# DLRM tower: first-layer second half moved ahead of the pair products, and new pacing of the embedding gathers on the Pool queue

A Trainium2 kernel in raw Bass, reviewed for correctness before it was run.

## The reference

~~~python
import numpy as np
import jax
import jax.numpy as jnp
def _softmax(x, axis=-1):
    return jax.nn.softmax(x, axis=axis)
def _gelu(x):
    return jax.nn.gelu(x, approximate=True)
def _silu(x):
    return jax.nn.silu(x)
def _sigmoid(x):
    return jax.nn.sigmoid(x)
def _layernorm(x, axis=-1, eps=1e-05):
    m = jnp.mean(x, axis=axis, keepdims=True)
    v = jnp.var(x, axis=axis, keepdims=True)
    return (x - m) / jnp.sqrt(v + eps)
def _scatter_add(tgt, idx, src, axis=0):
    return tgt.at[idx].add(src)
def _segment_sum(src, seg, n):
    return jax.ops.segment_sum(src, seg, n)
kernel_name = 'mk_dlrm_tower_d1_rec_r8_2a03e6'
def setup_inputs(seed: int=0):
    np.random.seed(seed)
    _w = jnp.asarray
    def _rec_inputs():
        import jax
        import jax.numpy as jnp
        _tk = jax.random.key(seed)
        ids = jnp.stack([jax.random.randint(jax.random.fold_in(_tk, 200 + f), (2048,), 0, v, jnp.int32) for f, v in enumerate([1000, 1000, 125000, 1000, 12500, 1250, 1000, 12500, 1000, 1000, 1250, 1250, 1000, 1000, 1250, 1000, 1250, 1000, 1000, 1250, 1250, 12500, 1250, 1000, 12500, 1000])], axis=1)
        tbl_0 = 0.05 * jax.random.normal(jax.random.fold_in(_tk, 500 + 0), (1000, 128), jnp.float32)
        tbl_1 = 0.05 * jax.random.normal(jax.random.fold_in(_tk, 500 + 1), (1000, 128), jnp.float32)
        tbl_2 = 0.05 * jax.random.normal(jax.random.fold_in(_tk, 500 + 2), (125000, 128), jnp.float32)
        tbl_3 = 0.05 * jax.random.normal(jax.random.fold_in(_tk, 500 + 3), (1000, 128), jnp.float32)
        tbl_4 = 0.05 * jax.random.normal(jax.random.fold_in(_tk, 500 + 4), (12500, 128), jnp.float32)
        tbl_5 = 0.05 * jax.random.normal(jax.random.fold_in(_tk, 500 + 5), (1250, 128), jnp.float32)
        tbl_6 = 0.05 * jax.random.normal(jax.random.fold_in(_tk, 500 + 6), (1000, 128), jnp.float32)
        tbl_7 = 0.05 * jax.random.normal(jax.random.fold_in(_tk, 500 + 7), (12500, 128), jnp.float32)
        tbl_8 = 0.05 * jax.random.normal(jax.random.fold_in(_tk, 500 + 8), (1000, 128), jnp.float32)
        tbl_9 = 0.05 * jax.random.normal(jax.random.fold_in(_tk, 500 + 9), (1000, 128), jnp.float32)
        tbl_10 = 0.05 * jax.random.normal(jax.random.fold_in(_tk, 500 + 10), (1250, 128), jnp.float32)
        tbl_11 = 0.05 * jax.random.normal(jax.random.fold_in(_tk, 500 + 11), (1250, 128), jnp.float32)
        tbl_12 = 0.05 * jax.random.normal(jax.random.fold_in(_tk, 500 + 12), (1000, 128), jnp.float32)
        tbl_13 = 0.05 * jax.random.normal(jax.random.fold_in(_tk, 500 + 13), (1000, 128), jnp.float32)
        tbl_14 = 0.05 * jax.random.normal(jax.random.fold_in(_tk, 500 + 14), (1250, 128), jnp.float32)
        tbl_15 = 0.05 * jax.random.normal(jax.random.fold_in(_tk, 500 + 15), (1000, 128), jnp.float32)
        tbl_16 = 0.05 * jax.random.normal(jax.random.fold_in(_tk, 500 + 16), (1250, 128), jnp.float32)
        tbl_17 = 0.05 * jax.random.normal(jax.random.fold_in(_tk, 500 + 17), (1000, 128), jnp.float32)
        tbl_18 = 0.05 * jax.random.normal(jax.random.fold_in(_tk, 500 + 18), (1000, 128), jnp.float32)
        tbl_19 = 0.05 * jax.random.normal(jax.random.fold_in(_tk, 500 + 19), (1250, 128), jnp.float32)
        tbl_20 = 0.05 * jax.random.normal(jax.random.fold_in(_tk, 500 + 20), (1250, 128), jnp.float32)
        tbl_21 = 0.05 * jax.random.normal(jax.random.fold_in(_tk, 500 + 21), (12500, 128), jnp.float32)
        tbl_22 = 0.05 * jax.random.normal(jax.random.fold_in(_tk, 500 + 22), (1250, 128), jnp.float32)
        tbl_23 = 0.05 * jax.random.normal(jax.random.fold_in(_tk, 500 + 23), (1000, 128), jnp.float32)
        tbl_24 = 0.05 * jax.random.normal(jax.random.fold_in(_tk, 500 + 24), (12500, 128), jnp.float32)
        tbl_25 = 0.05 * jax.random.normal(jax.random.fold_in(_tk, 500 + 25), (1000, 128), jnp.float32)
        _rk = jax.random.fold_in(_tk, 7)
        r_dense_features = 7.22013e-05 + 1.00017 * jax.random.normal(jax.random.fold_in(_rk, 101), (2048, 128), jnp.float32)
        W_top1 = 0.0456912 * jax.random.normal(jax.random.fold_in(_tk, 801), (479, 512), jnp.float32)
        W_top2 = 0.0441942 * jax.random.normal(jax.random.fold_in(_tk, 802), (512, 256), jnp.float32)
        W_top3 = 0.0625 * jax.random.normal(jax.random.fold_in(_tk, 803), (256, 1), jnp.float32)
        b_top1 = jnp.zeros((512,), jnp.float32)
        b_top2 = jnp.zeros((256,), jnp.float32)
        return (r_dense_features, ids, tbl_0, tbl_1, tbl_2, tbl_3, tbl_4, tbl_5, tbl_6, tbl_7, tbl_8, tbl_9, tbl_10, tbl_11, tbl_12, tbl_13, tbl_14, tbl_15, tbl_16, tbl_17, tbl_18, tbl_19, tbl_20, tbl_21, tbl_22, tbl_23, tbl_24, tbl_25, W_top1, b_top1, W_top2, b_top2, W_top3)
    r_dense_features, ids, tbl_0, tbl_1, tbl_2, tbl_3, tbl_4, tbl_5, tbl_6, tbl_7, tbl_8, tbl_9, tbl_10, tbl_11, tbl_12, tbl_13, tbl_14, tbl_15, tbl_16, tbl_17, tbl_18, tbl_19, tbl_20, tbl_21, tbl_22, tbl_23, tbl_24, tbl_25, W_top1, b_top1, W_top2, b_top2, W_top3 = _rec_inputs()
    def _L0_rec_setup():
        import jax, jax.numpy as jnp
        import numpy as np
        FEATURE_NUM = 27
        key = jax.random.key(seed)
        k1, k2 = jax.random.split(key)
        B, N, D = (8192, FEATURE_NUM - 1, 128)
        dense_features = jax.random.normal(k1, (B, D), dtype=jnp.float32)
        sparse_features = jax.random.normal(k2, (B, N, D), dtype=jnp.float32)
        return {'dense_features': dense_features, 'sparse_features': sparse_features}
    _L0_rec_all = _L0_rec_setup()
    _L0_rec_in = {k: v for k, v in _L0_rec_all.items() if k in ()}
    del _L0_rec_all
    return {'r_dense_features': r_dense_features, 'ids': ids, 'tbl_0': tbl_0, 'tbl_1': tbl_1, 'tbl_2': tbl_2, 'tbl_3': tbl_3, 'tbl_4': tbl_4, 'tbl_5': tbl_5, 'tbl_6': tbl_6, 'tbl_7': tbl_7, 'tbl_8': tbl_8, 'tbl_9': tbl_9, 'tbl_10': tbl_10, 'tbl_11': tbl_11, 'tbl_12': tbl_12, 'tbl_13': tbl_13, 'tbl_14': tbl_14, 'tbl_15': tbl_15, 'tbl_16': tbl_16, 'tbl_17': tbl_17, 'tbl_18': tbl_18, 'tbl_19': tbl_19, 'tbl_20': tbl_20, 'tbl_21': tbl_21, 'tbl_22': tbl_22, 'tbl_23': tbl_23, 'tbl_24': tbl_24, 'tbl_25': tbl_25, 'W_top1': W_top1, 'b_top1': b_top1, 'W_top2': W_top2, 'b_top2': b_top2, 'W_top3': W_top3}
def reference(r_dense_features, ids, tbl_0, tbl_1, tbl_2, tbl_3, tbl_4, tbl_5, tbl_6, tbl_7, tbl_8, tbl_9, tbl_10, tbl_11, tbl_12, tbl_13, tbl_14, tbl_15, tbl_16, tbl_17, tbl_18, tbl_19, tbl_20, tbl_21, tbl_22, tbl_23, tbl_24, tbl_25, W_top1, b_top1, W_top2, b_top2, W_top3):
    import jax
    import jax.numpy as jnp
    def _L0_rec_ref(dense_features, sparse_features):
        import jax, jax.numpy as jnp
        import numpy as np
        FEATURE_NUM = 27
        combined = jnp.concatenate([dense_features[:, None, :], sparse_features], axis=1)
        interactions = jnp.einsum('bfd,bgd->bfg', combined, combined)
        iu, ju = jnp.triu_indices(FEATURE_NUM, k=1)
        return interactions[:, iu, ju]
    e = jnp.stack([tbl_0[ids[:, 0]], tbl_1[ids[:, 1]], tbl_2[ids[:, 2]], tbl_3[ids[:, 3]], tbl_4[ids[:, 4]], tbl_5[ids[:, 5]], tbl_6[ids[:, 6]], tbl_7[ids[:, 7]], tbl_8[ids[:, 8]], tbl_9[ids[:, 9]], tbl_10[ids[:, 10]], tbl_11[ids[:, 11]], tbl_12[ids[:, 12]], tbl_13[ids[:, 13]], tbl_14[ids[:, 14]], tbl_15[ids[:, 15]], tbl_16[ids[:, 16]], tbl_17[ids[:, 17]], tbl_18[ids[:, 18]], tbl_19[ids[:, 19]], tbl_20[ids[:, 20]], tbl_21[ids[:, 21]], tbl_22[ids[:, 22]], tbl_23[ids[:, 23]], tbl_24[ids[:, 24]], tbl_25[ids[:, 25]]], axis=1)
    z = _L0_rec_ref(r_dense_features, e)
    z = z.reshape(z.shape[0], -1)
    h = jnp.concatenate([z, r_dense_features], axis=1)
    h = jnp.maximum(h @ W_top1 + b_top1, 0.0)
    h = jnp.maximum(h @ W_top2 + b_top2, 0.0)
    y = h @ W_top3
    return y
_drawn_inputs = setup_inputs
def setup_inputs(seed=0):
    import zlib
    import numpy as np
    out = dict(_drawn_inputs(seed))
    spreads = {'b_top1': (0.0, 0.1), 'b_top2': (0.0, 0.1)}
    factors = {}
    for name, (base, spread) in spreads.items():
        noise = np.random.default_rng([zlib.crc32(name.encode()), seed]).standard_normal(out[name].shape)
        drawn = base * np.exp(spread * noise) if base else spread * noise
        out[name] = jnp.asarray(drawn.astype(out[name].dtype))
    for name, factor in factors.items():
        out[name] = (out[name] * factor).astype(out[name].dtype)
    return out
~~~

## The kernel before

This version passed the check below.

~~~python
import concourse.bass as bass
from concourse import mybir
from contextlib import ExitStack
NUM_HOT = 13
def dlrm_tower(nc, ids, dense, tables, ident, hot_ids, hot_tables, hot_rows, w1, b1, w2, b2, w3, out):
    fp32 = mybir.dt.float32
    fp32r = mybir.dt.float32r
    i16 = mybir.dt.int16
    i32 = mybir.dt.int32
    ALU = mybir.AluOpType
    ACT = mybir.ActivationFunctionType
    P = 128
    TILES = ids.shape[1]
    TURNS = TILES // 2
    NC = len(tables)
    NH = len(hot_tables)
    NR = NC + 1
    NF = NR + NH
    D = dense.shape[2]
    NJ = NF - 1
    HALF_K = 16
    SB = 2 * P
    HP_ROWS, HC = hot_rows.shape
    SLOTS = 3
    AHEAD = 4
    N1, N2 = w1.shape[1], w2.shape[1]
    C1, C2 = N1 // P, N2 // P
    PIECES, FILL = pair_pieces(NF)
    ZC = len(FILL)
    ZP = max(FILL)
    MOVED = 16 * len(PIECES)
    RELUS = C1 + C2
    GROUPS = [list(range(g, min(g + 4, NR))) for g in range(0, NR, 4)]
    NG = len(GROUPS)
    IDS_A = SLOTS
    HOT = [list(range(f, min(f + 2, NH))) for f in range(0, NH, 2)]
    assert NG == 4 and len(HOT) == 7 and C1 == 4 and C2 == 2
    TILE0 = [("hot", 0), ("hot", 1), ("rows", 0, 0), ("hot", 2), ("rows", 0, 1), ("rows", 0, 2), ("hot", 3),
             ("rows", 0, 3), ("hot", 4), ("hot", 5), ("hot", 6)]
    TILE1 = [("rows", 1, g) for g in range(NG)]
    UNITS = TILE0 + TILE1
    U = len(UNITS)
    BANKS = 3
    assert U % BANKS == 0
    STEPS = (TILE0[:7] + [("round_pairs",)] + TILE0[7:] + [("layer", "1a"), ("gram", 0)] + TILE1[:1]
             + [("layer", "1b")] + TILE1[1:3] + [("dense",)] + TILE1[3:] + [("layer", "2"), ("gram", 1), ("layer", "3")])
    ctx = ExitStack()
    with ctx:
        def sb(name, shape, dt=fp32):
            return ctx.enter_context(nc.sbuf_tensor(name, shape, dt))
        def sem(name):
            return ctx.enter_context(nc.semaphore(name))
        base = nc.sbuf_base
        lows = sb("lows", [P, NH * HC * D + (ZC + 1) * N1])
        hot_raw = lows[:, 0:NH * HC * D].rearrange("p (f c d) -> p f c d", f=NH, c=HC)
        w1_raw = lows[:, NH * HC * D:].rearrange("p (c n) -> p c n", n=N1)
        at = (base + 31) // 32 * 32
        hot_lo = nc.alloc_sbuf_tensor_at("hot_lo", [P, NH, HC, D], fp32r, offset=at)
        w1_lo = nc.alloc_sbuf_tensor_at("w1_lo", [P, ZC + 1, N1], fp32r, offset=at + NH * HC * D * 4)
        idx = sb("idx", [P, TILES, NC], i32)
        rows = sb("rows", [P, NR, D])
        feats = sb("feats", [D, 2, P, NF])
        dense_hi = sb("dense_hi", [D, SB], fp32r)
        dense_lo = sb("dense_lo", [D, SB], fp32r)
        gram = sb("gram", [P, NJ * P])
        pairs = sb("pairs", [P, ZC, SB])
        pairs_lo = pairs[:, :, :].bitcast(fp32r)
        pairs_hi = sb("pairs_hi", [P, ZC, SB], fp32r)
        h1 = sb("h1", [P, C1, SB])
        h2 = h1[:, 0:C2, :]
        ident_sb = sb("ident_sb", [P, P])
        w1_hi = sb("w1_hi", [P, ZC + 1, N1], fp32r)
        w2_sb = sb("w2_sb", [P, C1, N2])
        w3_sb = sb("w3_sb", [P, C2])
        b1_sb = sb("b1_sb", [P, C1])
        b2_sb = sb("b2_sb", [P, C2])
        hot_hi = sb("hot_hi", [P, NH, HC, D], fp32r)
        onehot = [sb(f"onehot{n}", [P, HC, SB], fp32r) for n in range(SLOTS)]
        hot_rows_sb = sb("hot_rows_sb", [P, HC])
        ids_b = sb("ids_b", [P, NH, SB], i16)
        y = gram[64:65, 0:TURNS * SB]
        psum = ctx.enter_context(nc.psum_tensor("psum", [P, 8, 512], fp32))
        FP, ROWS_P, GP, HP = (0, 1, 2), 3, (4, 5), (6, 7)
        LAST = (HP[0], FP[0], HP[1], FP[1])
        idx_in = sem("idx_in")
        dense_in = [sem(f"dense_in{t}") for t in range(2)]
        gathered = [[sem(f"gathered{t}_{g}") for g in range(NG)] for t in range(2)]
        raw_in = [sem(f"raw_in{f}") for f in range(NH)]
        ids_in = [sem(f"ids_in{n}") for n in range(2)]
        hot_rows_in = sem("hot_rows_in")
        ident_in = sem("ident_in")
        weights_in = sem("weights_in")
        raw_w1_in = sem("raw_w1_in")
        w1_rounded = sem("w1_rounded")
        w1_split = sem("w1_split")
        zeroed = sem("zeroed")
        pairs_rounded = sem("pairs_rounded")
        pairs_split = sem("pairs_split")
        dense_rounded = sem("dense_rounded")
        dense_split = sem("dense_split")
        hot_rounded = sem("hot_rounded")
        hot_split = sem("hot_split")
        row_numbers = sem("row_numbers")
        compared = sem("compared")
        hot_done = sem("hot_done")
        rows_done = sem("rows_done")
        feats_out = sem("feats_out")
        gram_done = [sem(f"gram_done{h}") for h in range(2)]
        gram_out = [sem(f"gram_out{h}") for h in range(2)]
        pairs_in = [sem(f"pairs_in{t}") for t in range(2)]
        mlp_a = sem("mlp_a")
        mlp_b = sem("mlp_b")
        relu_out = sem("relu_out")
        y_out = sem("y_out")
        stored = sem("stored")
        block = ctx.enter_context(nc.Block())
        def place(*unit):
            n = UNITS.index(unit)
            return n, FP[n % BANKS]
        def wait_feats(eng, s, *unit):
            eng.wait_ge(feats_out, U * s + place(*unit)[0] + 1)
        def wait_rows(eng, s, t, g):
            eng.wait_ge(rows_done, 2 * NG * s + NG * t + g + 1)
        def wait_rows_free(eng, s, t, g):
            if t == 1:
                wait_rows(eng, s, 0, g)
            elif s > 0:
                wait_rows(eng, s - 1, 1, g)
        def copy_gram(eng, copy, h, s, t, first):
            dst = gram[0:NJ, :].rearrange("i (j q h k) -> i j q h k", j=NJ, q=4, h=2)
            if t == 1:
                eng.wait_ge(pairs_in[0], MOVED * (s + 1))
            elif not first:
                eng.wait_ge(pairs_in[1], MOVED * s)
            eng.wait_ge(gram_done[h], 2 * s + t + 1)
            for q in range(4):
                copy(dst[:, :, q, h, :],
                     psum[32 * q:32 * q + NJ, GP[h], 0:HALF_K * NJ].rearrange(
                         "i (k j) -> i j k", j=NJ)).then_inc(gram_out[h], 1)
        def move_pairs(eng, t, pieces):
            for c, p0, n, j0, w in pieces:
                eng.dma_start(pairs[p0:p0 + n * w, c, t * P:(t + 1) * P],
                              gram[0:n, (j0 - 1) * P:(j0 - 1 + w) * P].rearrange(
                                  "i (j b) -> i j b", j=w)).then_inc(pairs_in[t], 16)
        LAST_HERE = PIECES[0::2]
        LAST_ACT = PIECES[1::2]
        @block.sync
        def _(sp):
            def load_ids(s, part):
                a, b = ((0, IDS_A), (IDS_A, NH))[part]
                if s > 0:
                    sp.wait_ge(compared, NH * (s - 1) + b)
                sp.dma_start(ids_b[:, a:b, :].rearrange("p f b -> p (f b)"),
                             hot_ids[s:s + 1, a * SB:b * SB].to_broadcast([P, (b - a) * SB])).then_inc(
                                 ids_in[part], 16)
            def load_dense(s, t):
                wait_rows_free(sp, s, t, 0)
                sp.dma_start(rows[:, 0, :], dense[2 * s + t, :, :]).then_inc(dense_in[t], 16)
            def wait_gram(s, t):
                if s == 0 and t == 0:
                    sp.wait_ge(zeroed, 1)
                elif t == 0:
                    sp.wait_ge(mlp_b, 2 * s - 1)
                for h in range(2):
                    sp.wait_ge(gram_out[h], 4 * (2 * s + t + 1))
            def load_table(f):
                src = hot_tables[f].rearrange("(p c) d -> p c d", c=HC)
                for a, b in ((0, 112), (112, HP_ROWS)):
                    sp.dma_start(hot_raw[a:b, f, :, :], src[a:b, :, :]).then_inc(raw_in[f], 16)
            sp.dma_start(hot_rows_sb[0:HP_ROWS, :], hot_rows).then_inc(hot_rows_in, 16)
            sp.dma_start(idx[:, :, :], ids).then_inc(idx_in, 16)
            sp.dma_start(ident_sb[:, :], ident).then_inc(ident_in, 16)
            load_ids(0, 0)
            load_table(0)
            load_table(1)
            load_table(2)
            load_dense(0, 0)
            load_table(3)
            load_ids(0, 1)
            for f in range(4, NH):
                load_table(f)
            sp.dma_start(w1_raw, w1.rearrange("(c p) n -> p c n", p=P)).then_inc(raw_w1_in, 16)
            sp.dma_start(w2_sb[:, :, :], w2.rearrange("(c p) n -> p c n", p=P)).then_inc(weights_in, 16)
            sp.dma_start(w3_sb[:, :], w3).then_inc(weights_in, 16)
            sp.dma_start(b1_sb[:, :], b1).then_inc(weights_in, 16)
            sp.dma_start(b2_sb[:, :], b2).then_inc(weights_in, 16)
            for s in range(TURNS):
                load_dense(s, 1)
                if s + 1 < TURNS:
                    load_ids(s + 1, 0)
                wait_gram(s, 0)
                move_pairs(sp, 0, PIECES)
                if s + 1 < TURNS:
                    load_ids(s + 1, 1)
                    load_dense(s + 1, 0)
                wait_gram(s, 1)
                move_pairs(sp, 1, PIECES if s + 1 < TURNS else LAST_HERE)
            sp.wait_ge(y_out, TURNS)
            sp.dma_start(out, y).then_inc(stored, 16)
            sp.wait_ge(stored, 16)
        @block.gpsimd
        def _(pool):
            pool.wait_ge(idx_in, 16)
            for s in range(TURNS):
                for t in range(2):
                    if s > 0 and t == 0:
                        pool.wait_ge(gram_done[1], 2 * s)
                    for g, features in enumerate(GROUPS):
                        wait_rows_free(pool, s, t, g)
                        for f in features:
                            if f > 0:
                                pool.indirect_dma_start(
                                    out=rows[:, f, :], out_offset=None, in_=tables[f - 1],
                                    in_offset=bass.IndirectOffsetOnAxis(ap=idx[:, 2 * s + t, f - 1:f], axis=0),
                                ).then_inc(gathered[t][g], 16)
        @block.vector
        def _(dve):
            def copy(o, x):
                return nc.vector.tensor_copy(o, x)
            def rest(f):
                dve.wait_ge(hot_rounded, f + 1)
                nc.vector.tensor_tensor(hot_lo[0:HP_ROWS, f, :, :].rearrange("p c d -> p (c d)"),
                                        hot_raw[0:HP_ROWS, f, :, :].rearrange("p c d -> p (c d)"),
                                        hot_hi[0:HP_ROWS, f, :, :].rearrange("p c d -> p (c d)").bitcast(fp32),
                                        ALU.subtract).then_inc(hot_split, 1)
            def compare(s, f, first):
                if f == 0 or f == IDS_A:
                    dve.wait_ge(ids_in[f // IDS_A], 16 * (s + 1))
                if f >= SLOTS:
                    dve.wait_ge(hot_done, NH * s + f - SLOTS + 1)
                elif not first:
                    dve.wait_ge(hot_done, NH * (s - 1) + (NH - 1 - (NH - 1 - f) % SLOTS) + 1)
                nc.vector.tensor_tensor(
                    onehot[f % SLOTS][0:HP_ROWS, :, :],
                    ids_b[0:HP_ROWS, f:f + 1, :].to_broadcast([HP_ROWS, HC, SB]),
                    psum[0:HP_ROWS, ROWS_P, 0:HC].rearrange("p (c o) -> p c o", o=1).to_broadcast(
                        [HP_ROWS, HC, SB]),
                    ALU.is_equal).then_inc(compared, 1)
            def rest_of_pairs(s):
                dve.wait_ge(pairs_rounded, s + 1)
                nc.vector.tensor_tensor(pairs_lo[0:ZP, :, :].rearrange("p c b -> p (c b)"),
                                        pairs[0:ZP, :, :].rearrange("p c b -> p (c b)"),
                                        pairs_hi[0:ZP, :, :].rearrange("p c b -> p (c b)").bitcast(fp32),
                                        ALU.subtract).then_inc(pairs_split, 1)
            def rest_of_dense(s):
                dve.wait_ge(dense_rounded, s + 1)
                nc.vector.tensor_tensor(dense_lo[:, :],
                                        feats[:, :, :, 0].rearrange("d t n -> d (t n)"),
                                        dense_hi[:, :].bitcast(fp32),
                                        ALU.subtract).then_inc(dense_split, 1)
            def turn(s, first, last):
                for f in range(SLOTS, NH):
                    compare(s, f, first)
                    if first:
                        rest(f)
                if first:
                    dve.wait_ge(w1_rounded, 1)
                    nc.vector.tensor_tensor(w1_lo[:, :, :].rearrange("p c n -> p (c n)"),
                                            w1_raw.rearrange("p c n -> p (c n)"),
                                            w1_hi[:, :, :].rearrange("p c n -> p (c n)").bitcast(fp32),
                                            ALU.subtract).then_inc(w1_split, 1)
                else:
                    rest_of_pairs(s - 1)
                if not last:
                    compare(s + 1, 0, False)
                copy_gram(dve, copy, 1, s, 0, first)
                if not last:
                    compare(s + 1, 1, False)
                    compare(s + 1, 2, False)
                rest_of_dense(s)
                copy_gram(dve, copy, 1, s, 1, first)
            nc.vector.memset(pairs[:, :, :], 0.0).then_inc(zeroed, 1)
            dve.wait_ge(row_numbers, 1)
            for f in range(SLOTS):
                compare(0, f, True)
                rest(f)
            turn(0, True, False)
            with dve.Fori(1, TURNS - 1) as s:
                turn(s, False, False)
            turn(TURNS - 1, False, True)
            rest_of_pairs(TURNS - 1)
        @block.scalar
        def _(act):
            def copy(o, x):
                return nc.scalar.activation(o, x, ACT.Copy)
            def round_hot(f):
                act.wait_ge(raw_in[f], 32)
                copy(hot_hi[0:HP_ROWS, f, :, :].rearrange("p c d -> p (c d)"),
                     hot_raw[0:HP_ROWS, f, :, :].rearrange("p c d -> p (c d)")).then_inc(hot_rounded, 1)
            def round_w1():
                act.wait_ge(raw_w1_in, 16)
                copy(w1_hi[:, :, :].rearrange("p c n -> p (c n)"),
                     w1_raw.rearrange("p c n -> p (c n)")).then_inc(w1_rounded, 1)
            def round_pairs(s):
                for t in range(2):
                    act.wait_ge(pairs_in[t], MOVED * (s + 1))
                copy(pairs_hi[0:ZP, :, :].rearrange("p c b -> p (c b)"),
                     pairs[0:ZP, :, :].rearrange("p c b -> p (c b)")).then_inc(pairs_rounded, 1)
            def copy_hot(s, u):
                n, bank = place("hot", u)
                a, w = HOT[u][0], len(HOT[u])
                act.wait_ge(hot_done, NH * s + a + w)
                copy(feats[:, :, :, NR + a:NR + a + w].rearrange("d t n f -> d (t n) f"),
                     psum[:, bank, 0:w * SB].rearrange("d (f n) -> d n f", f=w)).then_inc(feats_out, 1)
            def copy_rows(s, t, g, first):
                n, bank = place("rows", t, g)
                w = len(GROUPS[g])
                wait_rows(act, s, t, g)
                if g == 0 and not first:
                    act.wait_ge(dense_split, s)
                copy(feats[:, t, :, 4 * g:4 * g + w],
                     psum[:, bank, 0:w * P].rearrange("d (f n) -> d n f", f=w)).then_inc(feats_out, 1)
            def round_dense(s):
                for t in range(2):
                    wait_feats(act, s, "rows", t, 0)
                copy(dense_hi[:, :], feats[:, :, :, 0].rearrange("d t n -> d (t n)")).then_inc(dense_rounded, 1)
            def relu(dst, bias, bank, chunks):
                for n, c in enumerate(chunks):
                    nc.scalar.activation(dst[:, c, :], psum[:, bank, n * SB:(n + 1) * SB], ACT.Relu,
                                         bias=bias[:, c:c + 1]).then_inc(relu_out, 1)
            def last_layer1(s):
                for c in range(C1):
                    act.wait_ge((mlp_a, mlp_b)[c // 2], 2 * s + 1)
                    nc.scalar.activation(h1[:, c, :], psum[:, LAST[c], 0:SB], ACT.Relu,
                                         bias=b1_sb[:, c:c + 1]).then_inc(relu_out, 1)
            def layer1a(s):
                act.wait_ge(mlp_a, 2 * s + 1)
                relu(h1, b1_sb, HP[0], (0, 1))
            def layer1b(s):
                act.wait_ge(mlp_b, 2 * s + 1)
                relu(h1, b1_sb, HP[1], (2, 3))
            def layer2(s):
                act.wait_ge(mlp_a, 2 * s + 2)
                relu(h2, b2_sb, HP[0], (0, 1))
            def layer3(s):
                act.wait_ge(mlp_b, 2 * s + 2)
                copy(y[:, bass.ds(s * SB, SB)], psum[0:1, HP[1], 0:SB]).then_inc(y_out, 1)
            layers = {"1a": layer1a, "1b": layer1b, "2": layer2, "3": layer3}
            def turn(s, first):
                for kind, *n in STEPS:
                    if kind == "hot":
                        copy_hot(s, *n)
                        if first:
                            for f in (2 * n[0] + AHEAD, 2 * n[0] + AHEAD + 1):
                                if f < NH:
                                    round_hot(f)
                            if n[0] == len(HOT) - 1:
                                round_w1()
                    elif kind == "rows":
                        copy_rows(s, *n, first)
                    elif kind == "gram":
                        copy_gram(act, copy, 0, s, *n, first)
                    elif kind == "dense":
                        round_dense(s)
                    elif kind == "round_pairs" and not first:
                        round_pairs(s - 1)
                    elif kind == "layer" and not first:
                        layers[n[0]](s - 1)
            act.wait_ge(hot_rows_in, 16)
            copy(psum[0:HP_ROWS, ROWS_P, 0:HC], hot_rows_sb[0:HP_ROWS, :]).then_inc(row_numbers, 1)
            for f in range(AHEAD):
                round_hot(f)
            turn(0, True)
            act.wait_ge(weights_in, 16 * 4)
            with act.Fori(1, TURNS) as s:
                turn(s, False)
            for h in range(2):
                act.wait_ge(gram_out[h], 8 * TURNS)
            move_pairs(act, 1, LAST_ACT)
            round_pairs(TURNS - 1)
            last_layer1(TURNS - 1)
            layer2(TURNS - 1)
            layer3(TURNS - 1)
        @block.tensor
        def _(pe):
            def wait_bank(s, n):
                if not (isinstance(s, int) and U * s + n < BANKS):
                    pe.wait_ge(feats_out, U * s + n - BANKS + 1)
            def hot(s, u, first):
                n, bank = place("hot", u)
                wait_bank(s, n)
                for f in HOT[u]:
                    pe.wait_ge(compared, NH * s + f + 1)
                    for part in (hot_hi, hot_lo):
                        if first:
                            pe.wait_ge(hot_rounded if part is hot_hi else hot_split, f + 1)
                        for c in range(HC):
                            mm = nc.tensor.matmul(psum[:, bank, (f % 2) * SB:(f % 2 + 1) * SB],
                                                  part[0:HP_ROWS, f, c, :],
                                                  onehot[f % SLOTS][0:HP_ROWS, c, :],
                                                  start=(part is hot_hi and c == 0),
                                                  stop=(part is hot_lo and c == HC - 1))
                    mm.then_inc(hot_done, 1)
            def transposes(s, t, g):
                n, bank = place("rows", t, g)
                if g == 0:
                    pe.wait_ge(dense_in[t], 16 * (s + 1))
                pe.wait_ge(gathered[t][g], 16 * sum(f > 0 for f in GROUPS[g]) * (s + 1))
                wait_bank(s, n)
                for m, f in enumerate(GROUPS[g]):
                    mm = nc.tensor.transpose(psum[:, bank, m * P:(m + 1) * P], rows[:, f, :], ident_sb[:, :])
                mm.then_inc(rows_done, 1)
            def grams(s, t, first):
                wait_feats(pe, s, *(TILE0, TILE1)[t][-1])
                for h in range(2):
                    if not (first and t == 0):
                        pe.wait_ge(gram_out[h], 4 * (2 * s + t))
                    for k in range(HALF_K):
                        for q in range(4):
                            n = 32 * q + HALF_K * h + k
                            mm = nc.tensor.matmul(psum[32 * q:32 * q + NJ, GP[h], k * NJ:(k + 1) * NJ],
                                                  feats[:, t, n, 0:NJ], feats[:, t, n, 1:NF],
                                                  start=True, stop=True)
                    mm.then_inc(gram_done[h], 1)
            def layer1_piece(o, c, n):
                z = (n - 1) % (ZC + 1)
                if n == 0:
                    rows_in, x_hi, x_lo = D, dense_hi[:, :], dense_lo[:, :]
                else:
                    rows_in, x_hi, x_lo = FILL[z], pairs_hi[0:FILL[z], z, :], pairs_lo[0:FILL[z], z, :]
                w_hi, w_lo = (w[0:rows_in, z, c * P:(c + 1) * P] for w in (w1_hi, w1_lo))
                nc.tensor.matmul(o, w_hi, x_hi, start=(n == 0), stop=False)
                nc.tensor.matmul(o, w_hi, x_lo, start=False, stop=False)
                return nc.tensor.matmul(o, w_lo, x_hi, start=False, stop=(n == ZC))
            def layer1(half, done):
                for c in (2 * half, 2 * half + 1):
                    for n in range(ZC + 1):
                        mm = layer1_piece(psum[:, HP[half], (c % 2) * SB:(c % 2 + 1) * SB], c, n)
                mm.then_inc(done, 1)
            def last_layer1(s):
                pe.wait_ge(dense_split, s + 1)
                pe.wait_ge(relu_out, RELUS * s)
                pe.wait_ge(y_out, s)
                pe.wait_ge(feats_out, U * (s + 1))
                for c in range(C1):
                    layer1_piece(psum[:, LAST[c], 0:SB], c, 0)
                pe.wait_ge(pairs_split, s + 1)
                for c in range(C1):
                    for n in range(1, ZC + 1):
                        mm = layer1_piece(psum[:, LAST[c], 0:SB], c, n)
                    if c % 2 == 1:
                        mm.then_inc((mlp_a, mlp_b)[c // 2], 1)
            def layer1a(s):
                pe.wait_ge(pairs_split, s + 1)
                pe.wait_ge(dense_split, s + 1)
                pe.wait_ge(w1_split, 1)
                if not (isinstance(s, int) and s == 0):
                    pe.wait_ge(relu_out, RELUS * s)
                layer1(0, mlp_a)
            def layer1b(s):
                if not (isinstance(s, int) and s == 0):
                    pe.wait_ge(y_out, s)
                layer1(1, mlp_b)
            def layer2(s):
                pe.wait_ge(relu_out, RELUS * s + 2)
                for m in range(C2):
                    for c in range(C1):
                        if m == 0 and c > 1:
                            pe.wait_ge(relu_out, RELUS * s + c + 1)
                        mm = nc.tensor.matmul(psum[:, HP[0], m * SB:(m + 1) * SB],
                                              w2_sb[:, c, m * P:(m + 1) * P], h1[:, c, :],
                                              start=(c == 0), stop=(c == C1 - 1))
                mm.then_inc(mlp_a, 1)
            def layer3(s):
                pe.wait_ge(relu_out, RELUS * (s + 1))
                for m in range(C2):
                    mm = nc.tensor.matmul(psum[0:1, HP[1], 0:SB], w3_sb[:, m:m + 1], h2[:, m, :],
                                          start=(m == 0), stop=(m == C2 - 1))
                mm.then_inc(mlp_b, 1)
            layers = {"1a": layer1a, "1b": layer1b, "2": layer2, "3": layer3}
            def turn(s, first):
                for kind, *n in STEPS:
                    if kind == "hot":
                        hot(s, *n, first)
                    elif kind == "rows":
                        transposes(s, *n)
                    elif kind == "gram":
                        grams(s, *n, first)
                    elif kind == "layer" and not first:
                        layers[n[0]](s - 1)
            pe.wait_ge(ident_in, 16)
            turn(0, True)
            pe.wait_ge(weights_in, 16 * 4)
            with pe.Fori(1, TURNS) as s:
                turn(s, False)
            last_layer1(TURNS - 1)
            layer2(TURNS - 1)
            layer3(TURNS - 1)
def pair_pieces(nf):
    blocks, top = [], nf - 1
    while top > 0:
        w = min(3, top)
        blocks.append((top, top - w + 1, w))
        top -= w
    size = [n * w for n, _, w in blocks]
    def place(fill, at):
        if at == len(blocks):
            return []
        for c in range(len(fill)):
            if fill[c] + size[at] <= 128:
                rest = place(fill[:c] + [fill[c] + size[at]] + fill[c + 1:], at + 1)
                if rest is not None:
                    return [c] + rest
        return None
    chunks = -(-sum(size) // 128)
    while (placed := place([0] * chunks, 0)) is None:
        chunks += 1
    fill, pieces = [0] * chunks, []
    for c, (n, j0, w) in zip(placed, blocks):
        pieces.append((c, fill[c], n, j0, w))
        fill[c] += n * w
    return pieces, fill
def kernel(**inputs):
    import numpy as np
    import concourse.bacc as bacc
    from concourse.bass_utils import run_bass_kernel_spmd
    ids = np.asarray(inputs["ids"])
    dense = np.asarray(inputs["r_dense_features"])
    w1 = np.asarray(inputs["W_top1"])
    tables = [np.asarray(inputs[f"tbl_{f}"]) for f in range(ids.shape[1])]
    batch, d = dense.shape
    nf = len(tables) + 1
    hot = [f for f, x in enumerate(tables) if x.shape[0] == 1000][:NUM_HOT]
    cold = [f for f in range(len(tables)) if f not in hot]
    order = [0] + [f + 1 for f in cold + hot]
    def by_tile(a):
        return a.reshape(batch // 128, 128, -1)
    pieces, fill = pair_pieces(nf)
    rows = np.full((len(fill) + 1, 128), -1)
    row_of = {(i, j): n for n, (i, j) in enumerate(zip(*np.triu_indices(nf, 1)))}
    for c, p0, n, j0, w in pieces:
        for i in range(n):
            for j in range(j0, j0 + w):
                if i < j:
                    rows[c, p0 + w * i + j - j0] = row_of[tuple(sorted((order[i], order[j])))]
    rows[-1, :d] = len(row_of) + np.arange(d)
    padded = np.concatenate([w1, np.zeros((1, w1.shape[1]), w1.dtype)])
    arrays = {
        "ids": by_tile(ids)[:, :, cold].transpose(1, 0, 2),
        "dense": by_tile(dense),
        "ident": np.eye(128, dtype=np.float32),
        "hot_ids": np.ascontiguousarray(ids[:, hot].T).view(np.int16)[:, 0::2].reshape(
            len(hot), batch // 256, 256).transpose(1, 0, 2).reshape(batch // 256, -1),
        "hot_rows": np.arange(1000, dtype=np.float32).reshape(125, 8),
        "w1": padded[rows.ravel()],
        "b1": np.asarray(inputs["b_top1"]).reshape(-1, 128).T,
        "w2": np.asarray(inputs["W_top2"]),
        "b2": np.asarray(inputs["b_top2"]).reshape(-1, 128).T,
        "w3": np.asarray(inputs["W_top3"]).reshape(-1, 128).T,
    }
    for f, x in enumerate(tables):
        arrays[f"table{f}"] = x
    arrays = {k: np.ascontiguousarray(v) for k, v in arrays.items()}
    nc = bacc.Bacc("TRN2", target_bir_lowering=False, num_devices=1, dynamic_dma_scratch_size=8192)
    ap = {k: nc.dram_tensor(k, v.shape, mybir.dt.from_np(v.dtype), kind="ExternalInput").ap()
          for k, v in arrays.items()}
    out = nc.dram_tensor("out", (1, batch), mybir.dt.float32, kind="ExternalOutput").ap()
    dlrm_tower(nc, ap["ids"], ap["dense"], [ap[f"table{f}"] for f in cold], ap["ident"], ap["hot_ids"],
               [ap[f"table{f}"] for f in hot], ap["hot_rows"],
               ap["w1"], ap["b1"], ap["w2"], ap["b2"], ap["w3"], out)
    r = run_bass_kernel_spmd(nc, [arrays], core_ids=[0])
    return r.results[0]["out"].reshape(batch, 1)
~~~

## The change

The second half of the first MLP layer now runs directly after the first half, before the tile-0 pair products, so `mlp_b` rises sooner and the move of new pairs can start sooner. On the Pool queue, from turn 1 on, each group of gathers except the first group of tile 1 is issued once all but one gather of the group before it have landed, which limits the gathers in flight while keeping the queue fed. The wait for the previous turn's pair products moves from the first gather group to the second, so the first group can start earlier.

~~~diff
--- before.py
+++ after.py
@@ -41,10 +41,10 @@
     UNITS = TILE0 + TILE1
     U = len(UNITS)
     BANKS = 3
     assert U % BANKS == 0
-    STEPS = (TILE0[:7] + [("round_pairs",)] + TILE0[7:] + [("layer", "1a"), ("gram", 0)] + TILE1[:1]
-             + [("layer", "1b")] + TILE1[1:3] + [("dense",)] + TILE1[3:] + [("layer", "2"), ("gram", 1), ("layer", "3")])
+    STEPS = (TILE0[:7] + [("round_pairs",)] + TILE0[7:] + [("layer", "1a"), ("layer", "1b"), ("gram", 0)] + TILE1[:3]
+             + [("dense",)] + TILE1[3:] + [("layer", "2"), ("gram", 1), ("layer", "3")])
     ctx = ExitStack()
     with ctx:
         def sb(name, shape, dt=fp32):
             return ctx.enter_context(nc.sbuf_tensor(name, shape, dt))
@@ -199,15 +199,22 @@
             sp.dma_start(out, y).then_inc(stored, 16)
             sp.wait_ge(stored, 16)
         @block.gpsimd
         def _(pool):
+            def wait_landed(s, t, g):
+                if g > 0:
+                    pool.wait_ge(gathered[t][g - 1], 16 * (sum(f > 0 for f in GROUPS[g - 1]) * (s + 1) - 1))
+                elif t == 0:
+                    pool.wait_ge(gathered[1][NG - 1], 16 * (len(GROUPS[NG - 1]) * s - 1))
             pool.wait_ge(idx_in, 16)
             for s in range(TURNS):
                 for t in range(2):
-                    if s > 0 and t == 0:
-                        pool.wait_ge(gram_done[1], 2 * s)
                     for g, features in enumerate(GROUPS):
                         wait_rows_free(pool, s, t, g)
+                        if s > 0:
+                            wait_landed(s, t, g)
+                        if s > 0 and t == 0 and g == 1:
+                            pool.wait_ge(gram_done[1], 2 * s)
                         for f in features:
                             if f > 0:
                                 pool.indirect_dma_start(
                                     out=rows[:, f, :], out_offset=None, in_=tables[f - 1],
~~~

## The check

The check is the build for the chip, then a run in the instruction-level simulator with its race detector on. The run must end, and the outputs must be finite and agree with the reference within bounds. The ways it can end:

A. it passes
B. a data race: two accesses to the same memory (SBUF, PSUM or DRAM) that nothing orders, a PSUM bank conflict among them
C. a semaphore race: a wait that different increments can meet, or an increment or clear that is not ordered with a wait and can change what the wait sees
D. deadlock or hang: instructions wait on each other for ever, whether the build finds the cycle, the simulator stops, or the run times out
E. NaN or inf turns up in an output or on the way
F. wrong values: finite, but they differ from the reference by more than the check allows
G. a read of memory that was never written or still holds another tile's data, or an access out of bounds
H. the build refuses the kernel: no space, an operand or instruction that the hardware rules do not allow, or a check of the builder such as low-precision accumulation
I. the chip stops the program with an error

## The review, before the run

**Sizes.** Thirteen tables are hot and thirteen cold, so `NR` = 14 and `GROUPS` holds 3, 4, 4 and 2 gathers. There are 8 turns, and the Pool loop is unrolled.

**Reordered layer 1b.**
- Bank `HP[1]`: PE's `pe.wait_ge(y_out, s)` still holds layer 1b until the previous layer 3 was copied out. ACT waits `mlp_b >= 2*s + 1` before reading. Safe.
- Bank `HP[0]`: layer 2 waits `RELUS * s + 2`, so ACT has read both halves. Safe.
- `h1`/`h2`: ACT writes `h2` after `mlp_a >= 2*s + 2`, when layer 2 has read `h1`. The next layer 1a ReLU follows layer 3 on PE and ACT. Safe.
- `dense_hi`, `dense_lo`: ACT passes layer 1b before `round_dense`, and DVE follows through `dense_rounded`. Safe.
- `pairs`: SP waits `mlp_b >= 2*s - 1` before moving new pairs in. That value is layer 1b of turn s-1, and it now comes earlier. Safe.
- Cycles: layer 1a/1b need `pairs_split`, `dense_split`, `relu_out` and `y_out`. None depends on turn s's `gram` step. ACT and PE share `STEPS`, so their orders agree. `UNITS` is unchanged, so `feats_out` counts and banks 0 to 2 are unchanged.

**Pool: overwriting `rows`.** `wait_rows_free` is unchanged and orders each gather after the transposes that read the slot. PE's full-count wait on `gathered` orders the earlier write too. Moving the `gram_done[1]` wait to g == 1 removes no needed ordering, because group 0 writes only `rows[:, 1..3, :]`. Every new wait asks for fewer increments than were already issued, so none can hang.

**Pool: the new waits.** This place deserves the least trust. The `- 1` sits inside the product: `16 * (sum(f > 0 for f in GROUPS[g - 1]) * (s + 1) - 1)`. The wait is therefore one whole gather short of the group.

- First trip, s=1, t=0, g=0: `gathered[1][3] >= 16 * (2*1 - 1) = 16`. The gathers of features 12 and 13 in turn 0 each add 16, for a total of 32. Before this wait Pool has waited only for `rows_done` of unit (0,1,0), which says nothing about group 3. Both can be in flight, and either one reaches 16.
- Next, s=1, t=0, g=1: `gathered[0][0] >= 16 * (3*2 - 1) = 80`. Turn 0 left 48, and three new gathers add 48. Any two of the three satisfy the wait.
- Each later group of 4 has the same form: any three of four.

Nothing in the code orders these completions. The Trainium skill's DMA page (DMA: Bandwidth & Descriptors) says DMAs on one engine and queue are not ordered in completion. It also says a semaphore shared by transfers in flight can be satisfied by the wrong one, so each slot in flight needs its own semaphore.

The rest of the kernel follows that rule. `raw_in[f]` is one semaphore per table, `gathered[t][g]` one per group. `weights_in` and `pairs_in` are shared, but their waits ask for the full sum of everything issued. PE's wait on `gathered[t][g]` is also the full sum. The new waits are the only partial waits on a semaphore with several unordered DMAs.

No data hangs on the partial wait, since the next gathers write other `rows` slots and PE keeps its full wait. Values would be right and no memory race follows. A detector that checks semaphores themselves should still report a wait that different increments can meet. It escapes only if the simulator treats Pool-queue DMAs as completing in issue order.

**Numerics, shapes, uninitialised reads.** Unchanged from the passing version.

Chances: A 23%, B 4%, C 67%, D 2%, E 0.5%, F 1%, G 0.5%, H 1.5%, I 0.5%.

Forecast: C

## The result

The version failed with a semaphore race.

~~~text
SemaphoreRace: Pool (I-420) waits for semaphore $110 gathered1_3 >= 16, which can be met by Pool (I-413) (incremented it to 16) and also by Pool (I-416) (incremented it to 32): on hardware the wait may pass after either.
~~~

## The repair

A later version passed the same check. Against the failing version:

~~~diff
--- before.py
+++ after.py
@@ -85,6 +85,7 @@
         idx_in = sem("idx_in")
         dense_in = [sem(f"dense_in{t}") for t in range(2)]
         gathered = [[sem(f"gathered{t}_{g}") for g in range(NG)] for t in range(2)]
+        gathered_last = [[sem(f"gathered_last{t}_{g}") for g in range(NG)] for t in range(2)]
         raw_in = [sem(f"raw_in{f}") for f in range(NH)]
         ids_in = [sem(f"ids_in{n}") for n in range(2)]
         hot_rows_in = sem("hot_rows_in")
@@ -126,6 +127,8 @@
                 wait_rows(eng, s, 0, g)
             elif s > 0:
                 wait_rows(eng, s - 1, 1, g)
+        def wait_gathered(eng, s, t, g):
+            eng.wait_ge(gathered[t][g], 16 * (sum(f > 0 for f in GROUPS[g]) - 1) * (s + 1))
         def copy_gram(eng, copy, h, s, t, first):
             dst = gram[0:NJ, :].rearrange("i (j q h k) -> i j q h k", j=NJ, q=4, h=2)
             if t == 1:
@@ -202,9 +205,9 @@
         def _(pool):
             def wait_landed(s, t, g):
                 if g > 0:
-                    pool.wait_ge(gathered[t][g - 1], 16 * (sum(f > 0 for f in GROUPS[g - 1]) * (s + 1) - 1))
+                    wait_gathered(pool, s, t, g - 1)
                 elif t == 0:
-                    pool.wait_ge(gathered[1][NG - 1], 16 * (len(GROUPS[NG - 1]) * s - 1))
+                    wait_gathered(pool, s - 1, 1, NG - 1)
             pool.wait_ge(idx_in, 16)
             for s in range(TURNS):
                 for t in range(2):
@@ -219,7 +222,7 @@
                                 pool.indirect_dma_start(
                                     out=rows[:, f, :], out_offset=None, in_=tables[f - 1],
                                     in_offset=bass.IndirectOffsetOnAxis(ap=idx[:, 2 * s + t, f - 1:f], axis=0),
-                                ).then_inc(gathered[t][g], 16)
+                                ).then_inc((gathered_last if f == features[-1] else gathered)[t][g], 16)
         @block.vector
         def _(dve):
             def copy(o, x):
@@ -402,7 +405,8 @@
                 n, bank = place("rows", t, g)
                 if g == 0:
                     pe.wait_ge(dense_in[t], 16 * (s + 1))
-                pe.wait_ge(gathered[t][g], 16 * sum(f > 0 for f in GROUPS[g]) * (s + 1))
+                wait_gathered(pe, s, t, g)
+                pe.wait_ge(gathered_last[t][g], 16 * (s + 1))
                 wait_bank(s, n)
                 for m, f in enumerate(GROUPS[g]):
                     mm = nc.tensor.transpose(psum[:, bank, m * P:(m + 1) * P], rows[:, f, :], ident_sb[:, :])
~~~

## Which parts matter

Each of these was run through the same check:

- only the part of the repair at lines 88 to 88 (from `raw_in = [sem(f"raw_in{f}") for f in range(NH)]`) of the failing version: failed with a semaphore race, as before
- only the part of the repair at lines 129 to 129 (from `def copy_gram(eng, copy, h, s, t, first):`) of the failing version: failed with a semaphore race, as before
- the repair without its part at lines 205 to 207 (from `pool.wait_ge(gathered[t][g - 1], 16 * (sum(f > 0 for f in GROUPS[g - 1`) of the failing version: deadlocked ("DeadlockException: Deadlock detected! / simulate(): machine quiescent with 7 timeline(s) still parked — deadlock: /   core 0 I-1191: parked on SemWait { wait: SyncWait { sync_type: semaphore, id: 149, ant_name: Some("hot_done"), wait_mode: sem_ge_reg, wait_value: None, wait_reg: Some("DVE_tmp_1188") }, receive_overhead_ns: 7 }")
- the repair without its part at lines 222 to 222 (from `).then_inc(gathered[t][g], 16)`) of the failing version: failed with a semaphore race ("SemaphoreRace: PE (I-1604) waits for semaphore $103 gathered0_0 >= 32, which can be met by Pool (I-337) (incremented it to 16), Pool (I-340) (incremented it to 32) and also by Pool (I-340) (incremented it to 32), Pool (I-343) (incremented it to 48): on hardware the wait may pass after either.")
- the repair without its part at lines 405 to 405 (from `pe.wait_ge(gathered[t][g], 16 * sum(f > 0 for f in GROUPS[g]) * (s + 1`) of the failing version: deadlocked ("DeadlockException: Deadlock detected! / simulate(): machine quiescent with 37 timeline(s) still parked — deadlock: /   core 0 I-1107: parked on SemWait { wait: SyncWait { sync_type: semaphore, id: 149, ant_name: Some("hot_done"), wait_mode: sem_ge_imm, wait_value: Some(5), wait_reg: None }, receive_overhead_ns: 7 }")

## Why

**The fault.** The cause is the pair of waits in `wait_landed`: `16 * (sum(f > 0 for f in GROUPS[g - 1]) * (s + 1) - 1)` and `16 * (len(GROUPS[NG - 1]) * s - 1)`. The `- 1` stands outside the gather count, so each wait asks for all but one gather's worth of a semaphore that several gathers raise by 16 each. No code orders those gathers' completions, so the value does not say which gathers have landed.

**The message.** `gathered1_3` is `gathered[1][3]`. `GROUPS[3]` is `[12, 13]`, so turn 0 raises it twice, to 16 and to 32. Pool waits on it only in the `elif t == 0` branch, and 16 * (2*s - 1) equals 16 only at s=1. I-420 is therefore the wait at s=1, t=0, g=0. I-413 and I-416 are turn 0's two gathers of that group.

Pool's earlier waits in this stretch are on `rows_done`. They reach unit (0, 1, 0) at most, which says nothing about group 3 of tile 1. Both gathers may be in flight, and either one meets the wait. The later waits have the same form: at s=1, t=0, g=1 the value is 80 of 96. The run stopped at the first one, so those were not reported.

**The repair.** The last gather of each group now raises `gathered_last[t][g]`, and the others raise `gathered[t][g]`. The helper `wait_gathered` asks for `16 * (sum(f > 0 for f in GROUPS[g]) - 1) * (s + 1)`, which is the full sum of everything on `gathered[t][g]` up to that turn. At the reported place, 16 is now the only value reached, by one gather.

PE waits for both full sums before it transposes. A later turn cannot raise them early, because `wait_rows_free` holds its gathers until PE's transposes have run. This is a cure: each wait now names a definite set of gathers, and one named gather of the waited group may still be in flight.

**What the part runs decide.**
- The new semaphores alone, or the helper alone, leave the race as before. They are only definitions.
- Without the new increment line, all three gathers of `GROUPS[0]` raise `gathered[0][0]`, while PE at turn 0 waits for 16 * 2 = 32 of 48. The same kind of race is reported on PE.
- Without PE's new waits, PE asks `gathered[0][0]` for 48, which only reaches 32. In code order PE has done hot 0 and hot 1, so `hot_done` is 4, and it parks at the first rows unit. DVE's compare of feature 7 in turn 0 needs 0 + 7 - 3 + 1 = 5, the printed value. DVE waits for PE, and PE waits for an increment that never comes.
- Without the change in `wait_landed`, Pool at s=1, t=0, g=1 asks `gathered[0][0]` for 80, and it reaches 64. Group 1's gathers come after that wait, so PE cannot pass unit (0, 1) of turn 1. With hot 0 to 2 done, `hot_done` stands at 19. DVE's compare of feature 9 needs 20. That fits the printed `hot_done` wait, whose value is not shown.

So the increment, the Pool waits and the PE waits must change together.

**What has nothing to do with it.** The reordered `STEPS` and the `gram_done[1]` wait moved to `g == 1` stand unchanged in the passing version.

**Not settled.** A Pool wait for the full sum on the old single semaphore would also be unambiguous, but it gives up the one gather in flight (not run).

## On a chip

On a chip the wait need not mean that all but one gather has landed. By the Trainium skill's page "DMA: Bandwidth & Descriptors", each of 16 DMA engines posts its own +1, so a partial count on a shared semaphore can be a mixture and need not mean that any one gather has landed. By the code, wrong values should not follow, since PE waits for the full sum before reading `rows` and the next gathers write other slots; only the pacing becomes loose, and whether that could do harm is not shown.

## The review in hindsight

The review named the cause and the letter. The deciding step was to put numbers into the first trip: "`gathered[1][3] >= 16 * (2*1 - 1) = 16`" against a total of 32, with "either one reaches 16". That is the tool's message almost word for word. It also kept the data question apart from the semaphore question: PE's full wait protects the values, yet the wait itself stays ambiguous.

One sentence is loose. "The rest of the kernel follows that rule" refers to one semaphore per transfer in flight, but `gathered[t][g]` is shared by up to four gathers and `raw_in[f]` by two loads. In the earlier version every such wait asked for the full sum, a point the review makes only afterwards.

"Pool has waited only for `rows_done` of unit (0,1,0)" leaves out Pool's earlier `rows_done` waits in turn 0. They do not change the conclusion.

## What to carry to other kernels

When a change adds a wait on a semaphore that several DMAs raise, compare the wait's value with the full sum that can have been issued by then. If it is less and nothing orders the completions, different completions can meet it, even when all the DMAs leave one queue. To let one transfer stay in flight, give that transfer its own semaphore and wait for the full sum of the others, and check that no later round can raise either semaphore before its waiters have passed. Then change the increments and every waiter together: here, leaving one out led to another race or to a deadlock.
